# A change to a kernel

A Trainium2 kernel in raw Bass. Each change is traced through the code before it is run; then its result is given, and at the end why.

## The inputs

From the reference program:

~~~python
kernel_name = 'mk_decoder_postln_d2_seqx_r8_7f5523'
~~~

The reference program's inputs, by name, type and shape:

~~~text
x: float32 [16, 256, 128]
ctx_768: float32 [16, 1601, 96]
L0_attn_qkv_w: float32 [384, 128]
L0_attn_out_w: float32 [128, 128]
L0_attn_out_b: float32 [128]
L0_xattn_w_q: float32 [128, 128]
L0_xattn_b_q: float32 [128]
L0_xattn_w_k: float32 [96, 128]
L0_xattn_b_k: float32 [128]
L0_xattn_w_v: float32 [96, 128]
L0_xattn_b_v: float32 [128]
L0_xattn_w_o: float32 [128, 128]
L0_xattn_b_o: float32 [128]
L0_ffn_gate_w: float32 [32, 128]
L0_ffn_e_bias: float32 [32]
L0_ffn_up_w: float32 [32, 64, 128]
L0_ffn_down_w: float32 [32, 128, 64]
L0_ffn_shared_up_w: float32 [256, 128]
L0_ffn_shared_down_w: float32 [128, 256]
L1_attn_A_log: float32 [128, 16]
L1_attn_B_mat: float32 [128, 16]
L1_attn_C_mat: float32 [128, 16]
L1_attn_D_vec: float32 [128]
L1_attn_W_dt: float32 [128, 128]
L1_attn_b_dt: float32 [128]
L1_xattn_Wq: float32 [128, 128]
L1_xattn_bq: float32 [128]
L1_xattn_Wkv: float32 [256, 96]
L1_xattn_bkv: float32 [256]
L1_xattn_Wo: float32 [128, 128]
L1_xattn_bo: float32 [128]
L1_ffn_W_fc: float32 [512, 128]
L1_ffn_b_fc: float32 [512]
L1_ffn_A_fc: float32 [16, 128]
L1_ffn_B_fc: float32 [512, 16]
L1_ffn_W_proj: float32 [128, 512]
L1_ffn_b_proj: float32 [128]
L1_ffn_A_proj: float32 [16, 512]
L1_ffn_B_proj: float32 [128, 16]
~~~

## The kernel

This version passes the check below. Parts that the changes do not touch are left out, as marked.

~~~python
from contextlib import ExitStack
import numpy as np
import concourse.bass as bass
from concourse import mybir
F32 = mybir.dt.float32
BF16 = mybir.dt.bfloat16
ALU = mybir.AluOpType
ACT = mybir.ActivationFunctionType
AX = mybir.AxisListType
P = 128
B, S, D = 16, 256, 128
H, DH = 16, 8
NKV, DC = 1601, 96
QT = S // P
NT = B * QT
EPS = 1e-5
SCALE = 1.0 / float(np.sqrt(np.float32(DH)))
PARTS = 3
PAIRS = H // 2
QUADS = 4
ROWS = P // 2
PASSES = (((0, 0), (0, 1), (1, 0), (1, 1), (0, 2)), ((2, 0), (1, 2), (2, 1), (2, 2)))
SHIFT = len(PASSES[1])
NPROD = PARTS * PARTS
VR = DH + 1
ONES_BF16 = 0x3F803F80
class Attention:
    def __init__(self, name, keys):
        self.name = name
        self.keys = keys
        self.cross = keys != S
        self.chunks = [(s, min(P, keys - s)) for s in range(0, keys, P)]
        self.nch = len(self.chunks)
        self.cps = (self.nch + 1) // 2
        self.uq = 4 * self.cps
        self.nb = QUADS * self.uq
        self.slots = self.nb // 2
        self.npr = 16
        assert self.nb % self.npr == 0
        if self.cross:
            self.block = (keys + 3) // 4
            self.block_step = (keys - 1) // 4
            assert 3 * self.block_step + self.block == keys
            self.kbufs, self.qbufs, self.kgroups = 1, 2, 4
            self.chunk_units = [(0, 4), (4, 8), (8, 13)]
            self.key_units = [(0, 512), (512, 1024), (1024, keys)]
            self.ksplit = [(s, min(512, keys - s)) for s in range(0, keys, 512)]
            self.split_of = [0, 1, 2, 2]
        else:
            self.block = keys
            self.kbufs, self.qbufs, self.kgroups = 3, 3, 1
            self.chunk_units = [(0, 2)]
            self.key_units = [(0, keys)]
            self.ksplit = [(0, keys)]
            self.split_of = [0]
        self.max_units = 16 if self.cross else 2
        self.bursts = [[c] for c in range(self.nch)] if self.cross else [list(range(self.nch))]
        self.reader = {"A": "dve", "XT": "act", "Q": "dve", "MT": "act", "OX": "dve", "ONT": "act", "OUT": "dve",
                       "K": "dve", "V": "dve"}
        self.schedule = self._schedule()
        self.first_it = min(t // self.slots for t, _ in self.schedule)
        self.last_it = B + max(t // self.slots for t, _ in self.schedule)
        self._plans = {}
        self.counts = {}
    def _schedule(self):
        s, u = self.slots, self.slots // QUADS
        out = []
        if self.cross:
            for g in range(QUADS):
                out += [(g * u - u - 6 + (a * u + 2) // 16, ("A", g, a)) for a in range(16)]
                out += [(g * u - 4, ("MT", g)), (g * u - 3, ("ROWS", g))]
            out += [(-s + 1, ("XT", 0)), (-s + 4, ("Q", 0)), (-s + 4, ("SPLIT_Q",)), (-s + 12, ("STACK_Q",))]
            out += [(-s + at, ("K", n)) for n, at in enumerate((9, 11, 13))]
            out += [(-s + (9, 11, 13)[self.split_of[j]], ("SPLIT_K", j)) for j in range(len(self.ksplit))]
            out += [(-s + at, ("V", n)) for n, at in enumerate((48, 52, 55))]
            out += [(-s + at, ("STACK_K", g)) for g, at in enumerate((27, 30, 44, s + 1))]
            out += [(-2 * s + 27, ("LOAD_C",))]
            bias, ox, ont, fin, ln = 2, (32, s + 3), s + 5, s + 7, s + 9
        else:
            for g in range(QUADS):
                out += [(g * u - s + a, ("A", g, a)) for a in range(2)]
                out += [(g * u - 5, ("MT", g)), (g * u - 5, ("ROWS", g))]
            out += [(-2 * s - 4, ("Q", 0)), (-2 * s - 4, ("SPLIT_Q",)), (-2 * s - 3, ("K", 0)),
                    (-2 * s - 3, ("SPLIT_K", 0)), (-2 * s + 2, ("V", 0)), (-3 * s - 3, ("LOAD_X",)),
                    (-2 * s, ("STACK_K", 0))]
            bias, ox, ont, fin, ln = 0, (2 * u + 2, 4 * u + 2), s + 4, s + 6, s + 7
        for g in range(QUADS):
            for cp in range(self.cps):
                for k in range(2):
                    out.append((g * u + 2 * cp + k, ("B", g, cp, k)))
            for n, cs in enumerate(self.bursts):
                out.append((g * u + 3 + (n if self.cross else 0), ("PV", g, n)))
            out.append((g * u + u + 1, ("EV", g)))
        out += [(at, ("OX", half)) for half, at in enumerate(ox)]
        out += [(ont, ("ONT", 0)), (bias, ("BIAS",)), (fin, ("OUT", 0)), (ln, ("LN",))]
        rank = {op: n for n, op in enumerate(("B", "A", "PV", "MT"))}
        return sorted(out, key=lambda e: (e[0], rank.get(e[1][0], 9)))
    def plan(self, i):
        if i not in self._plans:
            out = []
            for t, e in self.schedule:
                off = -(t // self.slots)
                if 0 <= i + off < B:
                    out.append((t % self.slots, off, e))
            rank = {op: n for n, op in enumerate(("B", "A", "PV", "MT"))}
            out.sort(key=lambda x: (x[0], rank.get(x[2][0], 9), x[1]))
            self._plans[i] = [(e[0], e[1:], off) for _, off, e in out]
        return self._plans[i]
    def ring(self, i):
        return [e for e in self.plan(i) if e[0] in self.reader]
    def count(self, units, who):
        return sum(who is None or self.reader[e[0]] == who for e in units)
    def base(self, i, who):
        return sum(self.count(self.ring(m), who) for m in range(self.first_it, i))
    def read(self, i, op, index, off):
        who = self.reader[op]
        for d in range(0, -4, -1):
            units = self.ring(i + d)
            at = [n for n, e in enumerate(units) if e == (op, index, off - d)]
            if at:
                return self.base(i + d, who) + self.count(units[:at[0] + 1], who)
        raise ValueError((op, index, off))
    def parity(self, i, k):
        return (self.base(i, None) + k) % 2
    def sT_bank(self, b, g):
        return g % 3 if self.cross else (b * self.nb + g) % 3
    def sT_before(self, b, g):
        n = b * self.nb + g
        for m in range(n - 1, -1, -1):
            if self.sT_bank(m // self.nb, m % self.nb) == self.sT_bank(b, g):
                return m + 1 - b * self.nb
        return None
def attention(nc, top, cfg, X, ident_f, ident_b, src_T, wts):
    n = cfg.name
    with ExitStack() as ctx:
        def sb(name, shape, dt):
            return ctx.enter_context(nc.sbuf_tensor(f"{n}_{name}", shape, dt))
        def pb(name, shape, dt):
            return ctx.enter_context(nc.psum_tensor(f"{n}_{name}", shape, dt))
        def sem(name):
            return top.enter_context(nc.semaphore(f"{n}_{name}"))
        NK, NB, UQ, CPS, NPR = cfg.keys, cfg.nb, cfg.uq, cfg.cps, cfg.npr
        NKP = NK + NK % 2
        NCHK = cfg.nch
        KD, KIN = (DC + 1, DC) if cfg.cross else (D, D)
        VB = cfg.qbufs
        wq = sb("wq", [D, D], F32)
        wk = sb("wk", [KD, D], F32)
        wv = sb("wv", [KD, D], F32)
        wo = sb("wo", [D, D], F32)
        bq = sb("bq", [D, 1], F32)
        bo = sb("bo", [P, D], F32)
        xT = sb("xT", [D, S], F32) if cfg.cross else None
        sT_in = [sb(f"in{j}", [KD, NK], F32) for j in range(2)]
        qf = sb("qf", [D, S], F32)
        kf = sb("kf", [D, NK], F32)
        res = sb("res", [D, 512], F32)
        if cfg.cross:
            qparts = sb("qparts", [D, PARTS, S], BF16)
            kparts = sb("kparts", [D, PARTS, NKP], BF16)
            Qs = [sb(f"Q{j}", [P, PAIRS, 2, S], BF16) for j in range(cfg.qbufs)]
            Ks = [sb(f"K{j}", [P, PAIRS, 2, NKP], BF16) for j in range(cfg.kbufs)]
        else:
            parts = sb("parts", [D, 2 * PARTS, S], BF16)
            qparts, kparts = parts[:, 0:PARTS, :], parts[:, PARTS:2 * PARTS, :]
            stacks = [sb(f"QK{j}", [P, 2, PAIRS, 2, S], BF16) for j in range(cfg.kbufs)]
            Qs, Ks = ([T[:, :, :, k, :].rearrange("p t a n -> p a t n") for T in stacks] for k in range(2))
        V = sb("V", [P, VB, NCHK, H, VR], F32)
        nm4 = sb("nm4", [P, 2, QT, 2, 2, 4], F32)
        nm = sb("nm", [P, 2, QT, 2, 2], F32)
        mres = sb("mres", [P, 2, QT, 2, 2], F32)
        mp = sb("mp", [P, 2, QT, 2, DH, 2], BF16)
        mst = sb("mst", [2 * DH * 2, 2, S], BF16)
        Pr = sb("Pr", [P, NPR, 2 * S], F32)
        OTs = sb("OTs", [P, QUADS, S], F32)
        rden = sb("rden", [P, 2, QT, H // 2], F32)
        On = sb("On", [P, QT, D], F32)
        OnT = sb("OnT", [D, S], F32)
        y = sb("y", [P, QT, D], F32)
        stats = sb("stats", [P, QT, 6], F32)
        mv = sb("mv", [P, QT, 2], F32)
        rstd = sb("rstd", [P, QT], F32)
        half_neg = sb("half_neg", [P, QT], F32)
        eps = sb("eps", [P, QT], F32)
        one = sb("one", [P, 1], F32)
        seen = sb("seen", [P, 1], F32)
        ring = pb("ring", [P, 2, 1024], F32)
        sT = pb("sT", [P, 3, 512], F32)
        oT = pb("oT", [P, 512], F32)
        w_loaded = sem("w_loaded")
        w_ready = sem("w_ready")
        rows_set = sem("rows_set")
        in_ready = [sem(f"in_ready{j}") for j in range(2)]
        biased = sem("biased")
        filled = sem("filled")
        by = {"dve": sem("ring_dve"), "act": sem("ring_act")}
        split_q = sem("split_q")
        split_k = sem("split_k")
# ... lines 199 to 210 left out
        NV = len(cfg.bursts)
        NW = QUADS * NV
        READY = 6 + 2 * (KD - KIN)
        SQ = 4
        SK = 4 * len(cfg.ksplit)
        STK = 16 * NPROD
        LOADED = 16 * (8 if cfg.cross else 6)
        KG = PAIRS // cfg.kgroups
        KP = P // cfg.kgroups
        def rows(c):
            return cfg.chunks[c][1]
        iterations = range(cfg.first_it, cfg.last_it + 1)
        def slot_free(pe, i, k):
            units = cfg.ring(i)[:k]
            for m in range(i - 1, cfg.first_it - 1, -1):
                if len(units) < 2:
                    units = cfg.ring(m) + units
            if len(units) >= 2:
                who = cfg.reader[units[-2][0]]
                pe.wait_ge(by[who], cfg.base(i, who) + cfg.count(cfg.ring(i)[:k], who) - cfg.count(units[-1:], who))
        def split(eng, src, dst, sm, at):
            r = res[:, 0:src.shape[1]]
            ones = one[:, :].broadcast_to([P, src.shape[1]])
            eng.tensor_tensor(dst[0], src, ones, ALU.mult).then_inc(sm, 1)
            eng.wait_ge(sm, at + 1)
            eng.tensor_tensor(r, src, dst[0], ALU.subtract).then_inc(sm, 1)
            eng.wait_ge(sm, at + 2)
            eng.tensor_tensor(dst[1], r, ones, ALU.mult).then_inc(sm, 1)
            eng.wait_ge(sm, at + 3)
            eng.tensor_tensor(dst[2], r, dst[1], ALU.subtract).then_inc(sm, 1)
        def split_step(eng, op, ix, off, i):
            b = i + off
            if op == "SPLIT_Q":
                eng.wait_ge(by["dve"], cfg.read(i, "Q", (0,), off))
                if b > 0:
                    if cfg.cross:
# ... lines 247 to 250 left out
                split(eng, qf[:, :], [qparts[:, a, :] for a in range(PARTS)], split_q, SQ * b)
            if op == "SPLIT_K":
                j = ix[0]
                eng.wait_ge(by["dve"], cfg.read(i, "K", (cfg.split_of[j],), off))
                if j == 0:
                    if b > 0:
# ... lines 257 to 259 left out
                else:
                    eng.wait_ge(split_k, SK * b + 4 * j)
                s, w = cfg.ksplit[j]
                split(eng, kf[:, s:s + w], [kparts[:, a, s:s + w] for a in range(PARTS)],
                      split_k, SK * b + 4 * j)
        def splitter(b):
            return "dve" if b == 0 else "pool"
        block = ctx.enter_context(nc.Block())
        @block.sync
        def _(sp):
# ... lines 270 to 276 left out
            for i in iterations:
                for op, ix, off in cfg.plan(i):
                    b = i + off
                    if op in ("LOAD_X", "LOAD_C"):
                        if b >= 2:
                            sp.wait_ge(by["dve"], cfg.read(i, "V", (len(cfg.chunk_units) - 1,), off - 2))
                        sp.dma_start(sT_in[b % 2][0:KIN, :], src_T[b]).then_inc(in_ready[b % 2], 16)
                    elif op == "STACK_Q":
# ... lines 285 to 289 left out
                        Q = Qs[b % cfg.qbufs]
                        for t, pairs in enumerate(PASSES):
                            for r, (a, _) in enumerate(pairs):
                                sp.dma_start(Q[r:P:DH, :, t, :], qparts[:, a, :]).then_inc(stacked_q, 16)
                    elif op == "STACK_K":
                        g = ix[0]
                        if b == 0:
                            sp.wait_ge(rows_set, cfg.qbufs + cfg.kbufs)
                        if b >= cfg.kbufs and not (cfg.cross and g == 0):
                            sp.wait_ge(scored, NB * (b - cfg.kbufs) + NB // cfg.kgroups * (g + 1))
                        if g == 0:
                            sp.wait_ge(split_k, SK * (b + 1))
                        for t, pairs in enumerate(PASSES):
                            for r, (qa, ka) in enumerate(pairs):
                                if cfg.cross:
                                    sp.dma_start(Ks[0][r:P:DH, g * KG:(g + 1) * KG, t, 0:NK],
                                                 kparts[g * KP:(g + 1) * KP, ka, 0:NK]).then_inc(stacked_k[g], 16)
                                else:
                                    sp.dma_start(stacks[b % cfg.kbufs][r:P:DH, t, :, :, :],
                                                 parts[:, qa:PARTS + ka + 1:PARTS + ka - qa, :])\
                                      .then_inc(stacked_k[0], 16)
                    elif op == "ROWS":
                        g = ix[0]
                        sp.wait_ge(by["act"], cfg.read(i, "MT", (g,), off))
                        sp.dma_start(Qs[b % cfg.qbufs][SHIFT:P:DH, 2 * g:2 * g + 2, 1, :], mst[:, g % 2, :])\
                          .then_inc(max_rows[g], 16)
        @block.gpsimd
        def _(pool):
# ... lines 318 to 327 left out
            for i in iterations:
                for op, ix, off in cfg.plan(i):
                    b = i + off
                    if op in ("SPLIT_Q", "SPLIT_K") and splitter(b) == "pool":
                        split_step(pool, op, ix, off, i)
                    if op == "A" and ix[1] == cfg.max_units - 1:
                        g = ix[0]
                        gq = b * QUADS + g
# ... lines 336 to 343 left out
                        else:
                            pool.wait_ge(by["dve"], cfg.read(i, op, ix, off))
                        if b * QUADS + g >= 2:
                            pool.wait_ge(max_rows[(g + 2) % QUADS], 16 * (b + g // 2))
                        pool.tensor_tensor(dst[0], src, ones, ALU.mult).then_inc(max_split, 1)
                        pool.wait_ge(max_split, 4 * gq + 1)
                        pool.tensor_tensor(left, src, dst[0], ALU.subtract).then_inc(max_split, 1)
                        pool.wait_ge(max_split, 4 * gq + 2)
                        pool.tensor_tensor(dst[1], left, ones, ALU.mult).then_inc(max_split, 1)
                        pool.wait_ge(max_split, 4 * gq + 3)
                        pool.tensor_tensor(dst[2], left, dst[1], ALU.subtract).then_inc(max_split, 1)
                    if op == "BIAS":
                        if cfg.cross:
                            pool.wait_ge(by["act"], cfg.read(i, "XT", (0,), off))
                        xb = X[:, QT * b:QT * (b + 1), :]
                        pool.tensor_tensor(xb, xb, bo[:, :].unsqueeze(1).broadcast_to([P, QT, D]), ALU.add)\
                            .then_inc(biased, 1)
                    if op == "OUT":
                        pool.wait_ge(ln_dve, 6 * b + 4)
                        pool.tensor_tensor(rstd[:, :], mv[:, :, 1], eps[:, :], ALU.add).then_inc(ln_pool, 1)
                        pool.wait_ge(ln_pool, 2 * b + 1)
                        pool.tensor_tensor(rstd[:, :], rstd[:, :], half_neg[:, :], ALU.pow).then_inc(ln_pool, 1)
        @block.tensor
        def _(pe):
            pe.wait_ge(w_loaded, LOADED)
            pe.wait_ge(w_ready, READY)
            for i in iterations:
                k = 0
                for op, ix, off in cfg.plan(i):
                    b = i + off
                    if op in cfg.reader:
                        slot_free(pe, i, k)
                        R = ring[:, cfg.parity(i, k), :]
                        k += 1
                    if op == "XT":
                        for t in range(QT):
                            mm = pe.transpose(R[:, t * P:(t + 1) * P], X[:, QT * b + t, :], ident_f[:, :])
                        mm.then_inc(filled, 1)
                    elif op == "Q":
                        if cfg.cross:
                            pe.wait_ge(by["act"], cfg.read(i, "XT", (0,), off))
                        else:
                            pe.wait_ge(in_ready[b % 2], 16 * (b // 2 + 1))
                        pe.matmul(R[:, 0:S], wq[:, :], (xT if cfg.cross else sT_in[b % 2])[:, :],
                                  start=True, stop=True).then_inc(filled, 1)
                    elif op == "K":
                        lo, hi = cfg.key_units[ix[0]]
                        if lo == 0 and cfg.cross:
                            pe.wait_ge(in_ready[b % 2], 16 * (b // 2 + 1))
                        for s in range(lo, hi, 512):
                            w = min(512, hi - s)
                            mm = pe.matmul(R[:, s - lo:s - lo + w], wk[:, :], sT_in[b % 2][:, s:s + w],
                                           start=True, stop=True)
                        mm.then_inc(filled, 1)
                    elif op == "V":
                        lo, hi = cfg.chunk_units[ix[0]]
                        for c in range(lo, hi):
                            s, r = cfg.chunks[c]
                            mm = pe.matmul(R[0:r, (c - lo) * D:(c - lo + 1) * D], sT_in[b % 2][:, s:s + r], wv[:, :],
                                           start=True, stop=True)
                        mm.then_inc(filled, 1)
                    elif op == "A":
                        g, a = ix
                        Q, K = Qs[b % cfg.qbufs], Ks[b % cfg.kbufs]
                        if a == 0:
                            if g == 0 and cfg.cross:
                                pe.wait_ge(stacked_q, STK * (b + 1))
                            if g % (QUADS // cfg.kgroups) == 0:
                                pe.wait_ge(stacked_k[g * cfg.kgroups // QUADS], STK * (b + 1))
                        pair = 2 * g + a // (cfg.max_units // 2)
                        if cfg.cross:
                            t, blk = a // 4 % 2, a % 4
                            s = blk * cfg.block_step
                            for j in range(2):
                                mm = pe.matmul(R[:, 512 * j:512 * j + cfg.block],
                                               Q[ROWS * j:ROWS * (j + 1), pair, 0, t * P:(t + 1) * P],
                                               K[ROWS * j:ROWS * (j + 1), pair, 0, s:s + cfg.block],
                                               start=True, stop=True)
                        else:
                            for t in range(QT):
                                for j in range(2):
                                    mm = pe.matmul(R[:, 512 * j + t * NK:512 * j + (t + 1) * NK],
                                                   Q[ROWS * j:ROWS * (j + 1), pair, 0, t * P:(t + 1) * P],
                                                   K[ROWS * j:ROWS * (j + 1), pair, 0, 0:NK], start=True, stop=True)
                        mm.then_inc(filled, 1)
                    elif op == "MT":
                        g = ix[0]
                        pe.wait_ge(max_split, 4 * (b * QUADS + g + 1))
                        mrow = R[:, 0:P].bitcast(BF16)
                        for t in range(QT):
                            mm = pe.transpose(mrow[0:4 * DH, t * P:(t + 1) * P],
                                              mp[:, g % 2, t].rearrange("p j d k -> p (j d k)"), ident_b[:, :])
                        mm.then_inc(filled, 1)
                    elif op == "B":
                        g, cp, pk = ix
                        Q, K = Qs[b % cfg.qbufs], Ks[b % cfg.kbufs]
                        u = g * UQ + 4 * cp + 2 * pk
                        pair = 2 * g + pk
                        if cp == 0 and pk == 0:
                            pe.wait_ge(max_rows[g], 16 * (b + 1))
                        before = [x for x in (cfg.sT_before(b, u), cfg.sT_before(b, u + 1)) if x is not None]
                        if before:
                            pe.wait_ge(exped, b * NB + max(before))
                        cs = range(2 * cp, min(2 * cp + 2, NCHK))
                        for c in cs:
                            s, r = cfg.chunks[c]
                            for t in range(2):
                                for j in range(2):
                                    mm = pe.matmul(sT[0:r, cfg.sT_bank(b, u + j), (c % 2) * S:(c % 2 + 1) * S],
                                                   K[ROWS * j:ROWS * (j + 1), pair, t, s:s + r],
                                                   Q[ROWS * j:ROWS * (j + 1), pair, t, :],
                                                   start=(t == 0), stop=(t == 1), skip_group_check=True)
                                    if t == 1 and c == cs[-1]:
                                        mm.then_inc(scored, 1)
                    elif op == "PV":
                        g, n_ = ix
                        gq = b * QUADS + g
                        pe.wait_ge(exped, b * NB + g * UQ + 4 * (cfg.bursts[n_][-1] // 2) + 4)
                        if n_ == 0:
                            if b * QUADS + g > 0:
                                pe.wait_ge(o_out, gq)
                            if g == 0:
                                pe.wait_ge(by["dve"], cfg.read(i, "V", (len(cfg.chunk_units) - 1,), off))
                        for c in cfg.bursts[n_]:
                            r = rows(c)
                            for j in range(4):
                                slot = (g * UQ + 4 * (c // 2) + j) % NPR
                                mm = pe.matmul(oT[32 * j:32 * j + VR, 0:S], V[0:r, b % VB, c, 4 * g + j, :],
                                               Pr[0:r, slot, (c % 2) * S:(c % 2 + 1) * S],
                                               start=(c == 0), stop=(c == NCHK - 1), tile_position=(0, 32 * j),
                                               skip_group_check=True)
                        mm.then_inc(weighed, 1)
                    elif op == "OX":
                        half = ix[0]
                        pe.wait_ge(o_out, b * QUADS + 2 * half + 2)
                        for t in range(QT):
                            for g in range(2):
                                mm = pe.transpose(R[:, (2 * t + g) * P:(2 * t + g + 1) * P],
                                                  OTs[:, 2 * half + g, t * P:(t + 1) * P], ident_f[:, :])
                        mm.then_inc(filled, 1)
                    elif op == "ONT":
                        pe.wait_ge(by["dve"], cfg.read(i, "OX", (1,), off))
                        for t in range(QT):
                            mm = pe.transpose(R[:, t * P:(t + 1) * P], On[:, t, :], ident_f[:, :])
                        mm.then_inc(filled, 1)
                    elif op == "OUT":
                        pe.wait_ge(by["act"], cfg.read(i, "ONT", (0,), off))
                        for t in range(QT):
                            mm = pe.matmul(R[:, t * D:(t + 1) * D], OnT[:, t * P:(t + 1) * P], wo[:, :],
                                           start=True, stop=True)
                        mm.then_inc(filled, 1)
        @block.scalar
        def _(act):
            act.wait_ge(w_ready, READY)
            for i in iterations:
                k = 0
                for op, ix, off in cfg.plan(i):
                    b = i + off
                    if op in cfg.reader:
                        R = ring[:, cfg.parity(i, k), :]
                        if cfg.reader[op] == "act":
                            act.wait_ge(filled, cfg.base(i, None) + k + 1)
                        k += 1
                    if op == "XT":
                        act.activation(xT[:, :], R[:, 0:S], ACT.Copy).then_inc(by["act"], 1)
                    elif op == "MT":
                        g = ix[0]
                        if b * QUADS + g >= 2:
                            act.wait_ge(max_rows[(g + 2) % QUADS], 16 * (b + g // 2))
                        act.activation(mst[:, g % 2, :], R[0:4 * DH, 0:P].bitcast(BF16), ACT.Copy)\
                           .then_inc(by["act"], 1)
                    elif op == "B":
                        g, cp, pk = ix
                        for j in range(2):
                            u = g * UQ + 4 * cp + 2 * pk + j
                            act.wait_ge(scored, b * NB + u + 1)
                            if b * NB + u >= NPR:
                                was = (u - NPR) % NB
                                last = min(was % UQ // 4 * 2 + 1, NCHK - 1)
                                done = was // UQ * NV + 1 + [last in cs for cs in cfg.bursts].index(True)
                                act.wait_ge(weighed, b * NW + done - (NW if u < NPR else 0))
                            nc_ = min(2, NCHK - 2 * cp)
                            r = rows(2 * cp)
                            act.activation(Pr[0:r, u % NPR, 0:nc_ * S], sT[0:r, cfg.sT_bank(b, u), 0:nc_ * S],
                                           ACT.Exp).then_inc(exped, 1)
                    elif op == "EV":
                        g = ix[0]
                        gq = b * QUADS + g
                        act.wait_ge(weighed, (gq + 1) * NV)
                        if b > 0:
                            act.wait_ge(by["dve"], cfg.read(i, "OX", (g // 2,), off - 1))
                        act.activation(OTs[:, g, :], oT[:, 0:S], ACT.Copy).then_inc(o_out, 1)
                    elif op == "ONT":
                        act.activation(OnT[:, :], R[:, 0:S], ACT.Copy).then_inc(by["act"], 1)
        @block.vector
        def _(dve):
            dve.memset(oT[:, :], 0.0).then_inc(w_ready, 1)
            if cfg.cross:
                for T in sT_in:
                    dve.memset(T[KIN:KD, :], 1.0).then_inc(w_ready, 1)
            dve.wait_ge(w_ready, READY)
            for i in iterations:
                k = 0
                for op, ix, off in cfg.plan(i):
                    b = i + off
                    if op in cfg.reader:
                        R = ring[:, cfg.parity(i, k), :]
                        if cfg.reader[op] == "dve":
                            dve.wait_ge(filled, cfg.base(i, None) + k + 1)
                        k += 1
                    if op in ("SPLIT_Q", "SPLIT_K") and splitter(b) == "dve":
                        split_step(dve, op, ix, off, i)
                    if op == "K":
                        lo, hi = cfg.key_units[ix[0]]
                        if lo == 0 and b > 0:
                            dve.wait_ge(split_k, SK * b)
                        dve.tensor_copy(kf[:, lo:hi], R[:, 0:hi - lo]).then_inc(by["dve"], 1)
                    elif op == "Q":
                        if b > 0:
                            dve.wait_ge(split_q, SQ * b)
                        dve.tensor_scalar(qf[:, :], R[:, 0:S], bq[:, 0:1], SCALE, ALU.add, ALU.mult)\
                           .then_inc(by["dve"], 1)
                    elif op == "V":
                        lo, hi = cfg.chunk_units[ix[0]]
                        if lo == 0 and b >= VB:
                            dve.wait_ge(weighed, NW * (b - VB + 1))
                        full = hi if rows(hi - 1) == P else hi - 1
                        last = dve.tensor_copy(
                            V[:, b % VB, lo:full, :, 0:DH],
                            R[:, 0:(full - lo) * D].rearrange("p (c h d) -> p c h d", h=H, d=DH))
                        if full < hi:
                            r = rows(full)
                            last = dve.tensor_copy(
                                V[0:r, b % VB, full, :, 0:DH],
                                R[0:r, (full - lo) * D:(full - lo + 1) * D].rearrange("p (h d) -> p h d", d=DH))
                        last.then_inc(by["dve"], 1)
                    elif op == "A":
                        g, a = ix
                        gq = b * QUADS + g
                        if a == 0 and b * QUADS + g >= 2:
                            dve.wait_ge(max_split, 4 * (gq - 1))
                        if cfg.cross:
                            pk, t, blk = a // 8, a // 4 % 2, a % 4
                            dve.tensor_reduce(nm4[:, g % 2, t, :, pk, blk],
                                              R.rearrange("p (j n) -> p j n", j=2)[:, :, 0:cfg.block],
                                              AX.X, ALU.max, negate=True).then_inc(by["dve"], 1)
                            if a == cfg.max_units - 1:
                                dve.wait_ge(by["dve"], cfg.read(i, op, ix, off))
                                dve.tensor_reduce(nm[:, g % 2].rearrange("p t j k -> p (t j k)"),
                                                  nm4[:, g % 2].rearrange("p t j k c -> p (t j k) c"),
                                                  AX.X, ALU.min).then_inc(max_done, 1)
                        else:
                            dve.tensor_reduce(nm[:, g % 2, :, :, a].rearrange("p t j -> p j t"),
                                              R.rearrange("p (j t n) -> p j t n", j=2, t=QT),
                                              AX.X, ALU.max, negate=True).then_inc(by["dve"], 1)
                    elif op == "OX":
                        half = ix[0]
# ... lines 601 to 603 left out
                        dve.tensor_tensor(
                            On[:, :, half * D // 2:(half + 1) * D // 2].rearrange("p t (h d) -> p t h d", d=DH),
                            o[:, :, :, 0:DH], rden[:, half].unsqueeze(3).broadcast_to([P, QT, H // 2, DH]),
                            ALU.mult).then_inc(by["dve"], 1)
                    elif op == "OUT":
                        xb = X[:, QT * b:QT * (b + 1), :]
                        dve.wait_ge(biased, b + 1)
                        dve.tensor_tensor(y[:, :, :], R[:, 0:QT * D].rearrange("p (t f) -> p t f", t=QT),
                                          xb, ALU.add).then_inc(by["dve"], 1)
                        dve.wait_ge(by["dve"], cfg.read(i, op, ix, off))
                        for t in range(QT):
                            dve.bn_stats(stats[:, t, :], y[:, t, :]).then_inc(ln_dve, 1)
# ... lines 616 to 624 left out
def constants(nc, ctx, x_dram, X, ident_f, ident_b, ones_row):
    x_in = ctx.enter_context(nc.semaphore("x_in"))
    set_ = ctx.enter_context(nc.semaphore("constants_set"))
# ... lines 628 to 630 left out
        def _(sp):
            for q in range(4):
                n = NT // 4
                sp.dma_start(X[:, q * n:(q + 1) * n, :],
                             x_dram.rearrange("b (t p) f -> p (b t) f", p=P)[:, q * n:(q + 1) * n, :])\
                  .then_inc(x_in, 16)
            sp.wait_ge(x_in, 16 * 4)
            sp.nop()
        @block.gpsimd
        def _(pool):
            pool.memset(ident_f[:, :], 0.0).then_inc(set_, 1)
            pool.memset(ident_b[:, :], 0.0).then_inc(set_, 1)
            pool.memset(ones_row[:, :], 1.0).then_inc(set_, 1)
            pool.wait_ge(set_, 3)
            for m in (ident_f, ident_b):
                pool.affine_select(out=m[:, :], in_=m[:, :], compare_op=ALU.not_equal, fill=1.0, base=0,
                                   pattern=[[-1, P]], channel_multiplier=1).then_inc(set_, 1)
def store(nc, ctx, X, out):
    stored = ctx.enter_context(nc.semaphore("stored"))
    with nc.Block() as block:
        @block.sync
        def _(sp):
            sp.dma_start(out.rearrange("b (t p) f -> p (b t) f", p=P), X[:, :, :]).then_inc(stored, 16)
            sp.wait_ge(stored, 16)
T = B * S
BLK = 512
BT = BLK // P
NBLK = T // BLK
NE, NGRP, TOPK, TOPG = 32, 8, 6, 4
MI, SI = 64, 256
ROUTED_SCALE = 2.5
SCALING = 2.0
def tiles(x, i):
    return x[:, i * BT:(i + 1) * BT, :] if isinstance(i, int) else x[:, bass.ds(i * BT, BT), :]
def experts(nc, top, X, ident_f, ident_b, a):
    NC = NE * MI // P
    NCH = NC + SI // P
    with ExitStack() as ctx:
        def sb(name, shape, dt):
            return ctx.enter_context(nc.sbuf_tensor(f"moe_{name}", shape, dt))
        def sem(name):
            return top.enter_context(nc.semaphore(f"moe_{name}"))
# ... lines 673 to 704 left out
        bank = ctx.enter_context(nc.psum_tensor("moe_bank", [P, 8, 512], F32))
        ROUTE = 44
        NW = 2 * NCH // 4
# ... lines 708 to 727 left out
        def weight_tile(j):
            return (raw_up[:, j, :], up[:, j, :]) if j < NCH else (raw_down[:, j - NCH, :], down[:, j - NCH, :])
        def took(n, eng):
            if n >= 4:
                eng.wait_ge(took_act if n % 2 == 0 else took_dve, (n - 4) // 2 + 1)
# ... lines 733 to 746 left out
        def _(sp):
            sp.dma_start(raw_gate[:, :], a["L0_ffn_gate_w"]).then_inc(loaded, 16)
            sp.dma_start(ebias[:, :], a["L0_ffn_e_bias"].partition_broadcast(P)).then_inc(loaded, 16)
            sp.dma_start(raw_up[:, 0:NC, :], a["L0_ffn_up_w"].rearrange("(m e) i h -> (e i) m h", e=P // MI))\
              .then_inc(loaded, 16)
            sp.dma_start(raw_up[:, NC:NCH, :], a["L0_ffn_shared_up_w"].rearrange("(m p) h -> p m h", p=P))\
              .then_inc(loaded, 16)
            sp.dma_start(raw_down[:, 0:NC, :].rearrange("h m (e i) -> h (m e) i", e=P // MI),
                         a["L0_ffn_down_w"].rearrange("e h i -> h e i")).then_inc(loaded, 16)
            sp.dma_start(raw_down[:, NC:NCH, :].rearrange("h m i -> h (m i)"), a["L0_ffn_shared_down_w"])\
              .then_inc(loaded, 16)
        @block.gpsimd
        def _(pool):
# ... lines 760 to 771 left out
            def roots(i):
                pool.wait_ge(ln_dve, i * (1 + 3 * BT) + 1 + 2 * BT)
                pool.tensor_tensor(rstd[:, :], mv[:, :, 1], eps[:, :], ALU.add).then_inc(ln_pool, 1)
                pool.wait_ge(ln_pool, 2 * i + 1)
                pool.tensor_tensor(rstd[:, :], rstd[:, :], half_neg[:, :], ALU.pow).then_inc(ln_pool, 1)
            def square(i, has_before):
                for m in range(NCH):
                    q = m % 3
                    if m < NC:
                        pool.wait_ge(scaled, i * NC + m + 1)
                        pool.tensor_tensor(hh[:, q, :], r[:, q, :], rc[:, q, :], ALU.mult).then_inc(hidden, 1)
                    else:
                        pool.wait_ge(relu, i * NCH + m + 1)
                        pool.tensor_tensor(hh[:, q, :], r[:, q, :], r[:, q, :], ALU.mult).then_inc(hidden, 1)
                    if has_before and m == 3:
                        roots(i - 1)
            square(0, False)
# ... lines 789 to 792 left out
        def _(pe):
# ... lines 794 to 826 left out
            def up_and_spread(i, m):
                first = isinstance(i, int) and i == 0 and m < 2
                xb, cb = ((x[:, i * BLK:(i + 1) * BLK] if isinstance(i, int) else x[:, bass.ds(i * BLK, BLK)])
                          for x in (xT, cT))
                if not first:
                    pe.wait_ge(relu, i * NCH + m - 1)
                pe.matmul(bank[:, m % 2, :], up[:, m, :], xb, start=True, stop=True).then_inc(up_done, 1)
                if m < NC:
                    if not first:
                        pe.wait_ge(scaled, i * NC + m - 1)
                    pe.matmul(bank[:, 2 + m % 2, :], sel[:, m, :], cb, start=True, stop=True)\
                      .then_inc(spread, 1)
            def output(i, m):
                pe.wait_ge(hidden, i * NCH + m + 1)
                if m == 0 and not (isinstance(i, int) and i == 0):
                    pe.wait_ge(ln_dve, (i - 1) * (1 + 3 * BT) + 1)
                for t in range(BT):
                    mm = pe.matmul(bank[:, 4, t * D:(t + 1) * D], hh[:, m % 3, t * P:(t + 1) * P], down[:, m, :],
                                   start=(m == 0 and t == 0), stop=(m == NCH - 1), skip_group_check=True)
                if m == NCH - 1:
                    mm.then_inc(summed, 1)
            def block_of(i, has_next):
                for m in range(NCH):
                    if m + 2 < NCH:
                        up_and_spread(i, m + 2)
                    elif has_next:
                        up_and_spread(i + 1, m + 2 - NCH)
                    output(i, m)
# ... lines 855 to 883 left out
            def rectify(i):
                for m in range(NCH):
                    act.wait_ge(up_done, i * NCH + m + 1)
                    if m >= 3 or not isinstance(i, int):
                        act.wait_ge(hidden, i * NCH + m - 2)
                    act.activation(r[:, m % 3, :], bank[:, m % 2, :], ACT.Relu).then_inc(relu, 1)
# ... lines 890 to 894 left out
        def _(dve):
            def link(ins):
                steps[0] += 1
                ins.then_inc(chain, 1)
                dve.wait_ge(chain, steps[0])
            def take(n):
                dve.wait_ge(turned, n + 1)
                if n <= NBLK:
                    dve.tensor_copy(xT[:, (n - 1) * BLK:n * BLK], bank[:, n % 4, :]).then_inc(took_dve, 1)
                else:
                    half(dve, 4 * (n - 1 - NBLK), n)
# ... lines 906 to 971 left out
            def residual(i):
                dve.wait_ge(summed, i + 1)
                dve.tensor_tensor(y[:, :, :], bank[:, 4, :].rearrange("p (t f) -> p t f", t=BT), tiles(X, i),
                                  ALU.add).then_inc(ln_dve, 1)
            def scale(i, has_before):
                for m in range(NC):
                    dve.wait_ge(spread, i * NC + m + 1)
                    dve.wait_ge(relu, i * NCH + m + 1)
                    dve.tensor_tensor(rc[:, m % 3, :], r[:, m % 3, :], bank[:, 2 + m % 2, :], ALU.mult)\
                       .then_inc(scaled, 1)
                    if has_before and m == 1:
                        if not (isinstance(i, int) and i == 1):
                            dve.wait_ge(ln_dve, (i - 1) * per)
                        residual(i - 1)
                    if has_before and m in (2, 3, 5):
                        layernorm_step(m, i - 1)
            def layernorm_step(m, i):
                layernorm(dve, y, X, i, stats, mv, rstd, ln_dve, i * per + 1, ln_pool, 2 * i + 2, seen,
                          steps={2: (0,), 3: (1,), 5: (2,)}[m])
# ... lines 991 to 996 left out
            layernorm(dve, y, X, NBLK - 1, stats, mv, rstd, ln_dve, (NBLK - 1) * per + 1, ln_pool,
                      2 * NBLK, seen)
def layernorm(dve, y, X, i, stats, mv, rstd, ln_dve, at, ln_pool, pool_at, seen, steps=(0, 1, 2)):
    if 0 in steps:
        dve.wait_ge(ln_dve, at)
        for t in range(BT):
            dve.bn_stats(stats[:, t, :], y[:, t, :]).then_inc(ln_dve, 1)
    if 1 in steps:
        dve.wait_ge(ln_dve, at + BT)
        dve.tensor_copy(seen[:, :], stats[:, 0, 0:1])
        for t in range(BT):
# ... lines 1008 to 1014 left out
def state_space(nc, top, X, ident_f, A_log, B_mat, C_mat, D_vec, W_dt, b_dt):
    with ExitStack() as ctx:
        def sb(name, shape, dt):
            return ctx.enter_context(nc.sbuf_tensor(f"ssm_{name}", shape, dt))
        def sem(name):
            return top.enter_context(nc.semaphore(f"ssm_{name}"))
        N = A_log.shape[1]
        HALF = T // 2
        HT = HALF // P
        QTR = T // 4
        raw_w = sb("raw_w", [D, D], F32)
        w = sb("w", [D, D], F32)
        bias = sb("bias", [D, 1], F32)
        a_log = sb("a_log", [D, N], F32)
        neg_a = sb("neg_a", [D, N + 2], F32)
# ... lines 1030 to 1045 left out
        bank = ctx.enter_context(nc.psum_tensor("ssm_bank", [P, 8, 512], F32))
# ... lines 1047 to 1063 left out
        def scratch(c, k):
            buf = (decay, state)[k // 2]
            return buf[:, c % 2, (k % 2) * QTR:(k % 2 + 1) * QTR]
        @block.sync
        def _(sp):
            for dst, src in ((raw_w[:, :], W_dt), (a_log[:, :], A_log), (bmat[:, :], B_mat),
                             (cmat[:, 0:N], C_mat), (cmat[:, N:N + 1], D_vec.rearrange("(p o) -> p o", o=1)),
                             (bias[:, :], b_dt.rearrange("(p o) -> p o", o=1))):
                sp.dma_start(dst, src, allow_slow_non_contiguous=True).then_inc(loaded, 16)
        @block.gpsimd
        def _(pool):
            pool.memset(eps[:, :], EPS).then_inc(consts, 1)
            pool.memset(half_neg[:, :], -0.5).then_inc(consts, 1)
            pool.wait_ge(consts, 2)
            with pool.Fori(0, NBLK) as i:
                pool.wait_ge(ln_dve, i * (1 + 3 * BT) + 1 + 2 * BT)
                pool.tensor_tensor(rstd[:, :], mv[:, :, 1], eps[:, :], ALU.add).then_inc(ln_pool, 1)
                pool.wait_ge(ln_pool, 2 * i + 1)
                pool.tensor_tensor(rstd[:, :], rstd[:, :], half_neg[:, :], ALU.pow).then_inc(ln_pool, 1)
        @block.tensor
        def _(pe):
# ... lines 1085 to 1098 left out
            def weigh(lhs, tile, rhs, first):
                return pe.matmul(bank[:, tile // BT, (tile % BT) * D:(tile % BT + 1) * D], lhs, rhs,
                                 start=first and tile % BT == 0, stop=True, skip_group_check=True)
            for h in range(2):
                for t in range(HT):
# ... lines 1104 to 1140 left out
        def _(dve):
# ... lines 1142 to 1146 left out
            def z(c):
                dve.wait_ge(proj, 2 * c + 2)
                dve.tensor_scalar(dt[:, c * QTR:(c + 1) * QTR].rearrange("p (a n) -> p a n", a=2),
                                  bank[:, 2 * c:2 * c + 2, :], bias[:, 0:1], None, ALU.add).then_inc(z_ready, 1)
            z(0)
            z(1)
# ... lines 1153 to 1164 left out
            for c in range(4):
                cols = slice(c * QTR, (c + 1) * QTR)
                e, one_e, ln, inv = (scratch(c, k) for k in range(4))
                dve.wait_ge(acts, 4 * c + 2)
                dve.tensor_scalar(one_e, e, 1.0, None, ALU.add).then_inc(softs, 1)
                dve.wait_ge(acts, 4 * c + 4)
                dve.wait_ge(softs, 5 * c + 1)
                dve.scalar_tensor_tensor(e, one_e, -1.0, e, ALU.add, ALU.subtract).then_inc(softs, 1)
                dve.scalar_tensor_tensor(dt[:, cols], dt[:, cols], 0.0, ln, ALU.max, ALU.add).then_inc(softs, 1)
                dve.wait_ge(softs, 5 * c + 2)
                dve.tensor_tensor(e, e, inv, ALU.mult).then_inc(softs, 1)
# ... lines 1176 to 1200 left out
def feed_forward(nc, top, X, ident_f, ones_row, W_fc, b_fc, A_fc, B_fc, W_proj, b_proj, A_proj, B_proj):
    with ExitStack() as ctx:
        def sb(name, shape, dt):
            return ctx.enter_context(nc.sbuf_tensor(f"ffn_{name}", shape, dt))
        def sem(name):
            return top.enter_context(nc.semaphore(f"ffn_{name}"))
        F = W_fc.shape[0]
        FC = F // P
        R = A_fc.shape[0]
        QMAX = 127.0
        ROUND = 1.5 * 2.0 ** 23
# ... lines 1212 to 1235 left out
        bank = ctx.enter_context(nc.psum_tensor("ffn_bank", [P, 8, 512], F32))
# ... lines 1237 to 1248 left out
        LOADS = 8
        QSTEPS = 9
        @block.sync
        def _(sp):
            for dst, src in ((raw[:, 0, :, :], W_fc.rearrange("(c p) i -> p c i", p=P)),
                             (raw[:, 1, :, :].rearrange("p c j -> p (c j)"), W_proj),
                             (a_fc[:, :], A_fc), (b_fc_raw[:, :, :], B_fc.rearrange("(c p) r -> p c r", p=P)),
                             (a_proj[:, :], A_proj), (b_proj_raw[:, :], B_proj),
                             (bias1[:, :], b_fc.rearrange("(c p) -> p c", p=P)),
                             (bias2[:, :], b_proj.rearrange("(o n) -> o n", o=1))):
                sp.dma_start(dst, src, allow_slow_non_contiguous=True).then_inc(loaded, 16)
        @block.gpsimd
        def _(pool):
            pool.memset(eps[:, :], EPS).then_inc(consts, 1)
            pool.memset(half_neg[:, :], -0.5).then_inc(consts, 1)
            pool.wait_ge(q_steps, 1)
            pool.partition_all_reduce(peaks[:, :], peak[:, :], P, bass.bass_isa.ReduceOp.max).then_inc(peaked, 1)
            pool.wait_ge(consts, 2)
            with pool.Fori(0, NBLK) as i:
                pool.wait_ge(ln_dve, i * (1 + 3 * BT) + 1 + 2 * BT)
                pool.tensor_tensor(rstd[:, :], mv[:, :, 1], eps[:, :], ALU.add).then_inc(ln_pool, 1)
                pool.wait_ge(ln_pool, 2 * i + 1)
                pool.tensor_tensor(rstd[:, :], rstd[:, :], half_neg[:, :], ALU.pow).then_inc(ln_pool, 1)
# ... lines 1272 to 1318 left out
        def _(act):
# ... lines 1320 to 1330 left out
            with act.Fori(0, NBLK) as i:
                for m in range(FC):
                    act.wait_ge(hidden, i * FC + m + 1)
                    act.activation(g[:, m, :], bank[:, m, :], ACT.Gelu, bias=bias1[:, m:m + 1]).then_inc(gelus, 1)
        @block.vector
        def _(dve):
            steps = [0]
            def link(ins):
                steps[0] += 1
                ins.then_inc(q_steps, 1)
                dve.wait_ge(q_steps, steps[0])
# ... lines 1342 to 1362 left out
def build(nc, a, out):
    with ExitStack() as ctx:
        def sb(name, shape, dt):
            return ctx.enter_context(nc.sbuf_tensor(name, shape, dt))
        X = sb("X", [P, NT, D], F32)
# ... lines 1368 to 1381 left out
_INS = ["x", "L0_ffn_gate_w", "L0_ffn_e_bias", "L0_ffn_up_w", "L0_ffn_down_w", "L0_ffn_shared_up_w",
# ... lines 1383 to 1385 left out
def by_pairs(w, groups):
    return w.reshape(w.shape[:-1] + (groups, PAIRS // groups, 2 * DH)).swapaxes(-1, -2).reshape(w.shape)
# ... lines 1388 to 1391 left out
    def put(n, q, k, v, o, bq, bo, groups):
        out.update({n + "_wq": by_pairs(q, 1), n + "_wk": by_pairs(k, groups), n + "_wv": v, n + "_wo": o,
                    n + "_bq": by_pairs(bq, 1), n + "_bo": bo})
# ... lines 1395 to 1405 left out
def kernel(**inputs):
# ... lines 1407 to 1415 left out
    for name, v in given.items():
        a = _np.ascontiguousarray(v)
        arrays[f"in_{name}_dram"] = a
        args[name] = nc.dram_tensor(f"in_{name}_dram", a.shape, _mybir.dt.from_np(a.dtype),
                                    kind="ExternalInput").ap()
    out = nc.dram_tensor("out_dram", arrays["in_x_dram"].shape, _mybir.dt.float32, kind="ExternalOutput").ap()
# ... lines 1422 to 1425 left out
~~~

## The check

Each version is built for the chip and then run in the instruction-level simulator with its race detector on. The run must end, and the outputs must be finite and agree with the reference within bounds. A version can fail by a data race, a semaphore race, a deadlock, NaN or inf, wrong values, a read of memory that it has not written, or a refusal by the build. The simulator fills memory that was never written with NaN and refuses most reads of bytes that still belong to an earlier tile.

## Change 1, to the kernel above

~~~diff
--- before.py
+++ after.py
@@ -67,15 +67,15 @@
         out = []
         if self.cross:
             for g in range(QUADS):
-                out += [(g * u - u - 6 + (a * u + 2) // 16, ("A", g, a)) for a in range(16)]
-                out += [(g * u - 4, ("MT", g)), (g * u - 3, ("ROWS", g))]
-            out += [(-s + 1, ("XT", 0)), (-s + 4, ("Q", 0)), (-s + 4, ("SPLIT_Q",)), (-s + 12, ("STACK_Q",))]
-            out += [(-s + at, ("K", n)) for n, at in enumerate((9, 11, 13))]
-            out += [(-s + (9, 11, 13)[self.split_of[j]], ("SPLIT_K", j)) for j in range(len(self.ksplit))]
-            out += [(-s + at, ("V", n)) for n, at in enumerate((48, 52, 55))]
-            out += [(-s + at, ("STACK_K", g)) for g, at in enumerate((27, 30, 44, s + 1))]
+                out += [(g * u - 2 * u + (a * u + 10) // 16, ("A", g, a)) for a in range(16)]
+                out += [(g * u - u + 2, ("MT", g)), (g * u - u + 3, ("ROWS", g))]
+            out += [(-s + 1, ("XT", 0)), (-s + 3, ("Q", 0)), (-s + 3, ("SPLIT_Q",)), (-s + 9, ("STACK_Q",))]
+            out += [(-s + at, ("K", n)) for n, at in enumerate((4, 6, 8))]
+            out += [(-s + (4, 6, 8)[self.split_of[j]], ("SPLIT_K", j)) for j in range(len(self.ksplit))]
+            out += [(at, ("V", n)) for n, at in enumerate((0, 5, 10))]
+            out += [(-s + at, ("STACK_K", g)) for g, at in enumerate((22, 30, 44, s + 1))]
             out += [(-2 * s + 27, ("LOAD_C",))]
-            bias, ox, ont, fin, ln = 2, (32, s + 3), s + 5, s + 7, s + 9
+            bias, ox, ont, fin, ln = 2, (32, s + 17), s + 19, s + 21, s + 23
         else:
             for g in range(QUADS):
                 out += [(g * u - s + a, ("A", g, a)) for a in range(2)]
~~~

### Trace

1. The diff is one hunk, in the cross branch of `_schedule` (s = 56, u = 14).
   - A units: start moves from g·14 − 20 to g·14 − 28. Touches `ring`, `nm4`, `nm`, `max_done`.
   - MT and ROWS: from g·14 − 4 and − 3 to g·14 − 12 and − 11. Touches `mp`, `mst`, Q row 4, `max_rows`.
   - Q and SPLIT_Q: from −52 to −53. STACK_Q: from −44 to −47. Touches `qf`, `qparts`, `res`, `Qs`.
   - K and SPLIT_K: from −47, −45, −43 to −52, −50, −48. Touches `kf`, `kparts`, `res`, `split_k`.
   - V: from −8, −4, −1 to 0, 5, 10. Touches `V`, `sT_in`, `by["dve"]`.
   - STACK_K group 0: from −29 to −34. Touches `Ks[0]`.
   - OX half 1, ONT, OUT, LN: from 59, 61, 63, 65 to 73, 75, 77, 79. Touches `OTs`, `On`, `OnT`, `y`, X.

2. Constants for 1601 keys: 13 chunks, `cps` = 7, `uq` = 28, `nb` = 112, `slots` = 56. The earliest entry is LOAD_C at −85, so `first_it` = −2. The latest is LN at 79, and 79 // 56 = 1, so `last_it` = 17. Both are the same as before the change. Every engine walks `cfg.plan(i)` in one order, by slot and then by the ranks B, A, PV, MT, others. A wait on something earlier in the plan can therefore be met; a wait on something later in the waiting engine's own stream needs care.

3. A, MT and ROWS. A group 0 runs at −28 to −15, since (15·14 + 10) // 16 = 13. Group 1 runs at −14 to −1, group 2 at 0 to 13, group 3 at 14 to 27. MT falls at −12, 2, 16, 30 and ROWS at −11, 3, 17, 31. B group g starts at 14g, after its ROWS. Does reuse of the two halves of `nm` and `mp` hold? `dve.wait_ge(max_split, 4 * (gq - 1))` asks for the pool's split two groups back, which is 28 slots earlier in the plan. `pool.wait_ge(max_rows[(g + 2) % QUADS], 16 * (b + g // 2))` asks for that group's ROWS. Both lie earlier, so these moves close.

4. STACK_K. The A groups wait on `stacked_k[g]`. The stacks are at −34, −26, −12 and 1, and the A groups start at −28, −14, 0 and 14, so each stack is issued first. For g ≥ 1 the wait on `scored` names B groups of b − 1 that end by slots 28, 42 and 56. These are −28, −14 and 0 seen from b, each before its stack.

5. STACK_K group 0 has no `scored` wait (`not (cfg.cross and g == 0)`). Can it overwrite K pairs 0 and 1 while B group 0 of b − 1 still reads them? Its `split_k` wait used to follow K unit 2 at −43, which comes after the last B of group 0 in that same slot. Now K unit 2 is at −48, slot 8 of b − 1, while B group 0 runs to slot 13, so that chain no longer covers it. Another chain does: sync issues ROWS group 2 of b − 1 at slot 17, before STACK_K at slot 22. ROWS waits `by["act"]` for MT at slot 16, and TensorE issues that MT after B group 0. The Trainium skill's tensor engine page states that matmuls start and complete in program order. So the overwrite is ordered.

6. Q, K and splits. For b = 0 the Vector queue does Q and SPLIT_Q at −53, then K and SPLIT_K from −52. Each split waits for reads earlier on that queue. `res` is shared. SPLIT_K's write of `res` comes after `eng.wait_ge(sm, at + 1)`, on a product queued behind the last SPLIT_Q read in the same strict FIFO. The guards for b > 0, on `qparts` and `kparts`, are left out.

7. V. The units are now at slots 0, 5 and 10 of iteration b. What consumes them? PV(g, n) sits at `g * u + 3 + n`, so PV(0, 0) is at slot 3. Its code has `if n_ == 0:` and, inside, `if g == 0: pe.wait_ge(by["dve"], cfg.read(i, "V", (len(cfg.chunk_units) - 1,), off))`. With three chunk units this names V unit 2. In the old schedule that unit was at −1, behind PV. It is now at slot 10, ahead of it.

8. Does `read` pick the current V or an older one? At i = 0, off = 0, d = 0 it looks for `("V", (2,), 0)` in `ring(0)`. The entry at slot 10 matches, so the target is `base(0, "dve")` plus the count through it. The base, from iteration −1, is 32 A units of groups 0 and 1, one Q and three K, which is 36. Up to slot 10, `ring(0)` holds 12 A units (a = 11 gives 164 // 16 = 10), V units 0, 1, 2, and Q and three K of batch 1. That is 19, so the target is 55.

9. What can `by["dve"]` reach while TensorE stands at PV(0, 0)? Issued before it in iteration 0 are A a = 0 to 3 (slots 0, 1, 2, 3; rank A precedes PV) and V unit 0 at slot 0. That makes 36 + 5 = 41. Each further increment needs `dve.wait_ge(filled, cfg.base(i, None) + k + 1)`, and `filled` is raised only by TensorE operations behind the PV wait: Q of batch 1 in slot 3 (rank 9), A a = 4, V unit 1 and so on. No other engine raises `by["dve"]`.

10. Could the queue get around this? The Trainium skill lets TensorE pull only LDWEIGHTS ahead; the matmuls stay in program order, and the sequencer holds at the wait. V unit 2's matmul stands after it in the same stream. TensorE therefore waits for 55 while only 41 can arrive, on every schedule. The other PV waits are not the obstacle: `exped` ≥ 4 is met by the B units of slots 0 and 1, and `o_out` is skipped at b = 0.

11. The tail moves. OX half 1 at slot 17 of b + 1 needs EV 3 at slot 1. EV 2 of b + 1 at slot 43 needs that OX. ONT at slot 19 precedes OX half 0 at slot 32 on TensorE, so `On` is read before it is rewritten. These orders hold.

12. Weighing: the stop at PV(0, 0) is certain, in iteration 0 of the cross attention. Nothing examined in iterations −2 and −1 shows an unordered access before it. The `Ks[0]` overwrite closes through ROWS. Left-out waits in `split_step` cannot supply the missing increments, since they come from ring reads behind TensorE's own wait. The forecast is that TensorE waits for ever on V unit 2, which it has yet to issue, and the other engines stall behind it.

Verdict before the run: it deadlocks (chance of passing: 2 in 100).

### Result

The version deadlocked.

~~~text
DeadlockException: Deadlock detected!
simulate(): machine quiescent with 29 timeline(s) still parked — deadlock:
  core 0 I-25129: parked on SemWait { wait: SyncWait { sync_type: semaphore, id: 150, ant_name: Some("cross0_scored"), wait_mode: sem_ge_imm, wait_value: Some(9), wait_reg: None }, receive_overhead_ns: 8 }
  core 0 I-31044: parked on SemWait { wait: SyncWait { sync_type: semaphore, id: 134, ant_name: Some("cross0_filled"), wait_mode: sem_ge_imm, wait_value: Some(46), wait_reg: None }, receive_overhead_ns: 11 }
  core 0 I-6690: parked on SemWait { wait: SyncWait { sync_type: semaphore, id: 137, ant_name: Some("cross0_split_q"), wait_mode: sem_ge_imm, wait_value: Some(8), wait_reg: None }, receive_overhead_ns: 0 }
  core 0 I-7637: parked on SemWait { wait: SyncWait { sync_type: semaphore, id: 135, ant_name: Some("cross0_ring_dve"), wait_mode: sem_ge_imm, wait_value: Some(42), wait_reg: None }, receive_overhead_ns: 8 }
[cut]
~~~

## Trying a fix

Steps 7 to 10 found it. Parked `cross0_scored` 9 (slot 4's B), `cross0_filled` 46 and `cross0_ring_dve` 42 (Q of batch 1) all await TensorE behind PV(0, 0); its own line is cut. Each burst must await only its chunk's V unit, keeping V at 0, 5, 10.

~~~diff
--- before.py
+++ after.py
@@ -463,6 +463,7 @@
                             if b * QUADS + g > 0:
                                 pe.wait_ge(o_out, gq)
-                            if g == 0:
-                                pe.wait_ge(by["dve"], cfg.read(i, "V", (len(cfg.chunk_units) - 1,), off))
+                        if g == 0:
+                            unit = [cfg.bursts[n_][-1] < hi for _, hi in cfg.chunk_units].index(True)
+                            pe.wait_ge(by["dve"], cfg.read(i, "V", (unit,), off))
                         for c in cfg.bursts[n_]:
                             r = rows(c)
~~~

Chunks 0, 4 and 8 are first weighed at slots 3, 7 and 11, after V units at 0, 5 and 10, so every wait names an earlier read. Later groups inherit unit 2's wait; self attention still selects unit 0. V reuse waits for all weighing two batches back, and `LOAD_C` at slot 27 follows unit 2. The risk is a hidden fault from the earlier splits or stacks, whose left-out guards likely hold. Chance of passing: 86 in 100.

The patched version passed the check.

The run confirms the simulator's acceptance, not a chip's; the patched version was not run on a chip. The patch cures the fault: group 0's bursts each wait for the unit that holds their chunk, 13 waits of which those at chunks 0, 4 and 8 are the first to name each unit. It gives up no part of the change. `LOAD_C` rightly keeps the last unit, since it overwrites the whole input. The words "left-out guards likely hold" in the text of the try were a guess, since those lines are not printed.

## Why change 1 failed

Rule, from the code: a wait must not need a later instruction of its own stream. In the passing kernel all V units ended at slot −1, before the first PV, so naming the last unit was harmless. A chip would hang too (not run): the hang guide of the Trainium skill names unsatisfiable semaphore waits as a cause.

The trace in hindsight. The forecast was right; steps 7 to 10 decided it and hold. One false step, harmless: step 3 says of the pool's split two groups back, "which is 28 slots earlier". That split is issued at the last A unit, a = 15, thirteen slots into its group, so it lies 15 slots before the wait at a = 0; the order still holds. Step 6 left the guards on `qparts` and `kparts` open as unprinted; that the patched version passes settles that doubt for the simulator.

To carry over. When a schedule change moves a producer in slots, recheck every wait on it in the issuing engine's own stream: a consumer waiting on the last unit of a group must come after that unit is issued, or wait unit by unit.
